# A change to a kernel

A Trainium2 kernel in raw Bass. Each change is traced through the code before it is run; then its result is given, and at the end why.

## The inputs

From the reference program:

~~~python
kernel_name = 'mk_seq_postln_d1_jaxref_r8_d2a42f'
~~~

The reference program's inputs, by name, type and shape:

~~~text
L0_attn_x: float32 [16, 256, 128]
L0_attn_Wq: float32 [128, 128]
L0_attn_Wk: float32 [32, 128]
L0_attn_Wv: float32 [32, 128]
L0_attn_Wg: float32 [32, 128]
L0_attn_Wo: float32 [128, 128]
L0_attn_q_gain: float32 [16]
L0_attn_lambda_param: float32 [16]
L0_ffn_cn_w1: float32 [128, 128]
L0_ffn_cn_b1: float32 [128]
L0_ffn_cn_w2: float32 [128, 64]
L0_ffn_cn_b2: float32 [64]
L0_ffn_cn_w3: float32 [64, 32]
L0_ffn_cn_b3: float32 [32]
L0_ffn_cn_w4: float32 [32, 1]
L0_ffn_cn_b4: float32 [1]
L0_ffn_gc_w1: float32 [128, 64]
L0_ffn_gc_b1: float32 [64]
L0_ffn_gc_w2: float32 [64, 32]
L0_ffn_gc_b2: float32 [32]
L0_ffn_gc_w3: float32 [32, 1]
L0_ffn_gc_b3: float32 [1]
L0_ffn_adaptive_range: float32 [1]
~~~

## The kernel

This version passes the check below. Parts that the changes do not touch are left out, as marked.

~~~python
import concourse.bass as bass
from concourse import mybir
from contextlib import ExitStack
F32 = mybir.dt.float32
BF16 = mybir.dt.bfloat16
I32 = mybir.dt.int32
ALU = mybir.AluOpType
ACT = mybir.ActivationFunctionType
AX = mybir.AxisListType
BATCH, SEQ, DIM = 16, 256, 128
HEADS, G, HD = 16, 4, 8
R = HEADS // G
HALF = HD // 2
T = SEQ // 128
KV = G * HD
QK = DIM + KV
PROJ = DIM + 3 * KV
SLOTS = 8
OUTROW = HALF + 1
PAD = 3 * OUTROW
VWIDTH = PAD + 32
SAFE_GAIN = 8.0
FUTURE = -1e30
CYCLES = 3
TOK = BATCH * SEQ
NEWTON = 2
ROOT_BITS = float(0x5F3759DF)
LN_EPS = 1e-5
TINY = 1e-15
RMS_EPS = 1.1920928955078125e-07
KINDS = [(0, 0), (0, 1), (1, 1)]
DIAGONAL = (0, 2)
PAIRS = G // 2
EDGE = 64
QUARTER = 32
PAST, LATE, MIDDLE = range(3)
TILES = ([(PAST, s, h) for s in range(2) for h in range(PAIRS)] + [(LATE, s, h) for s in range(2) for h in range(PAIRS)]
         + [(MIDDLE, None, None)])
TILE_BUFFER = (0, 1, 2, 0, 1, 2, 0, 1, 2)
TILE_BEFORE = (6, 7, 8, 0, 1, 2, 3, 4, 5)
MIX_PAD = OUTROW
MIX_WIDTH = MIX_PAD + 32
MIXES = 3
MIX_MIDDLE = 2
STORED_QUARTERS = ((0, 1, 2, 3), (3, 2, 1, 0))
TOKEN_QUARTERS = ((2, 1, 0, 3), (0, 1, 2, 3))
MASKS = 2 * 128 + 2 * EDGE + 128
BLOCKS = len(KINDS) * R * 2
def reach(eng, sem, n):
    if not isinstance(n, int) or n > 0:
        eng.wait_ge(sem, n)
def reach_alone(eng, sem, n, zeros_ready):
    eng.wait_ge(zeros_ready, 1)
    reach(eng, sem, n)
def block_batches(j, spread):
    c, m = divmod(j, 2)
    return [4 * c + (2 * n + m if spread else 2 * m + n) for n in range(2)]
def block_of(tile, h, j, spread):
    c, m = divmod(j, 2)
    at = h * TOK // 2 + c * 4 * SEQ
    half = tile[:, at:at + 4 * SEQ]
    if spread:
        return half.rearrange("p (a m n) -> p m a n", a=2, m=2)[:, m, :, :]
    return half.rearrange("p (m a n) -> p m a n", a=2, m=2)[:, m, :, :]
def enters_spread(u):
    return u // 2 % 2 == 1
def leaves_spread(u):
    return not enters_spread(u)
def block_kernel(nc, A, out):
    ctx = ExitStack()
    with ctx:
        def sb(name, shape, dt=F32):
            return ctx.enter_context(nc.sbuf_tensor(name, shape, dt))
        def ps(name, shape, dt=F32):
            return ctx.enter_context(nc.psum_tensor(name, shape, dt))
        def sem(name):
            return ctx.enter_context(nc.semaphore(name))
# ... lines 78 to 119 left out
        NQ = T * R * 2 * G
        NK = T * 2 * G
# ... lines 122 to 149 left out
        X = sb("X", [128, TOK])
        Y = sb("Y", [128, TOK])
# ... lines 152 to 191 left out
        S = [ps(f"S{i}", [128, 2, R * 128]) for i in range(3)]
        O = ps("O", [128, R * 128])
        M = ps("M", [128, 512])
        MB, MA, MC = S[2][:, 0, :], S[2][:, 1, :], M[:, :]
        Z_BANKS = (MB, MA, O[:, :], MC)
        BACK_BANKS = (S[1][:, 0, :], S[1][:, 1, :], S[0][:, 0, :], S[0][:, 1, :], MB, MA, O[:, :], MC)
        def back_chunk(f, t):
            bank = BACK_BANKS[0 if f == 7 and t >= 2 else f]
            return bank[:, t * 128:(t + 1) * 128]
        TURN_BANKS = (O[:, :].bitcast(BF16), S[2][:, 1, :].bitcast(BF16))
        KEY_BANK = S[2][:, 0, :].bitcast(BF16)
        MAX_BANKS = (S[1][:, 0, :], S[1][:, 1, :])
        MAX_TURN_BANKS = tuple(bank.bitcast(BF16) for bank in MAX_BANKS)
# ... lines 205 to 220 left out
        exp_done = [sem(f"exp_done_{n}") for n in range(len(TILES))]
        pv_done = [sem(f"pv_done_{m}") for m in range((len(TILES) + 1) // 2)]
        h1_done = [sem(f"h1_done{c}") for c in range(2)]
        gelu1_done = [sem(f"gelu1_done{c}") for c in range(2)]
# ... lines 225 to 243 left out
        def cycles(half_cycle):
            for u in range(2, 2 * CYCLES):
                half_cycle(u, u % 2)
        @block.sync
        def _(sp):
# ... lines 249 to 258 left out
            def load_projected(n, p):
                src = A["xT"][n + 2]
                sp.wait_ge(n_["proj_done"], n + 1)
                sp.dma_start(xT_in[p][:, :], src).then_inc(xT_loaded[p], 16)
            def load_residual(n, p):
                res = A["x"][n + 2].rearrange("(t p) d -> p t d", p=128)
                sp.wait_ge(n_["summed_done"], n + 1)
                sp.dma_start(x_res[p][:, :, :], res).then_inc(res_loaded[p], 16)
            def swap_halves(u, j):
                h = u % 2
                to, of = block_of(Y, h, j, leaves_spread(u)), block_of(X, h, j, leaves_spread(u))
                sp.wait_ge(X_done[j], u + 1)
                sp.dma_start(to[0:64], of[64:128]).then_inc(Y_loaded[h][j], 16)
                sp.dma_start(to[64:128], of[0:64]).then_inc(Y_loaded[h][j], 16)
            def swap_first(start, count):
                at = slice(start, start + 512)
                to_low, to_high, of_low, of_high = Y[0:64, at], Y[64:128, at], X0[0:64, at], X0[64:128, at]
                sp.wait_ge(n_["X0_ready"], count * 2)
                reach(sp, n_["first_Y_loaded"], (count - 1) * 32)
                sp.dma_start(to_low, of_high).then_inc(n_["first_Y_loaded"], 16)
                sp.dma_start(to_high, of_low).then_inc(n_["first_Y_loaded"], 16)
            def turn_parts(b):
                p = b % 2
                sp.wait_ge(n_["parts_ready"], b + 1)
                if b >= 2:
                    sp.wait_ge(scores_done[len(TILES) - 1], b - 1)
                sp.dma_start(qk[p][:, :, :], parts[:, :, :, :].rearrange("p u s d -> p (u s d)"), transpose=True)\
                  .then_inc(n_["qk_turned"], 16)
# ... lines 287 to 292 left out
            def load_weights(part):
                for dst, name in loads[3 * part:3 * part + 3]:
                    sp.dma_start(dst, A[name]).then_inc(n_["ffn_loaded"], 16)
# ... lines 296 to 298 left out
            for s in range(BATCH - 2):
                if s + 2 < BATCH - 2:
                    load_projected(s + 2, s % 2)
                if s >= 5 and s % 2 == 1:
                    swap_first(512 * (s // 2 - 2), s // 2 - 1)
                if s == 4:
# ... lines 305 to 328 left out
        def _(pe):
            def project(b, p, half_b):
                reach(pe, n_["qkvg_ready"], b)
                reach(pe, n_["summed_done"], b - 3)
                pe.wait_ge(xT_loaded[p], (half_b + 1) * 16)
                for t in range(T):
                    mm = pe.matmul(M[:, t * PROJ:(t + 1) * PROJ], xT_in[p][:, t * 128:(t + 1) * 128], w_proj[:, :],
                                   start=True, stop=True)
                mm.then_inc(n_["proj_done"], 1)
            def turn_queries(b, t, parts_in="parts_ready", turned="turned", banks=TURN_BANKS):
                if parts_in is not None:
                    pe.wait_ge(n_[parts_in], b + 1)
                bank = banks[t]
                for n in range(R * 2):
                    u = (t * R * 2 + n) * G
                    mm = pe.transpose(bank[:, n * 128:(n + 1) * 128],
                                      parts[:, u:u + G, :, :].rearrange("p u s d -> p (u s d)"), ident16[:, :])
                mm.then_inc(n_[f"q{t}_{turned}"], 1)
            def turn_first_keys():
                for n in range(T * 2):
                    u = NQ + n * G
                    mm = pe.transpose(KEY_BANK[:, n * 128:(n + 1) * 128],
                                      parts[:, u:u + G, :, :].rearrange("p u s d -> p (u s d)"), ident16[:, :])
                mm.then_inc(n_["k_turned"], 1)
            def keep_awake(count):
                pe.wait_ge(n_["warm_ready"], 1)
                for _ in range(count):
                    pe.matmul(S[0][:, 0, :], warm[:, 0:128], warm[:, :], start=True, stop=True)
            def operands_turned(b):
                if isinstance(b, int) and b == 0:
                    pe.wait_ge(n_["k_ready"], 2)
                    pe.wait_ge(n_["q0_ready"], 1)
                    pe.wait_ge(n_["q1_ready"], 2)
                else:
                    pe.wait_ge(n_["qk_turned"], b * 16)
            def past_operands_turned(b):
                if isinstance(b, int) and b == 0:
                    pe.wait_ge(n_["k_ready"], 1)
                    pe.wait_ge(n_["q1_ready"], 1)
                else:
                    pe.wait_ge(n_["qk_turned"], b * 16)
            def group_rows(g):
                return slice(32 * g, 32 * g + 32)
            def blocks_for_maximum(b, p):
                operands_turned(b)
                reach(pe, exp_done[7], b)
                for k, (kt, qt) in enumerate(KINDS):
                    for n in range(R * 2):
# ... lines 377 to 380 left out
                        for g in range(G):
# ... lines 382 to 385 left out
                            mm = pe.matmul(cols, qT[p][group_rows(g), qt, r, s, :], kT[p][group_rows(g), kt, s, :],
                                           start=True, stop=k not in DIAGONAL)
                            if k in DIAGONAL:
                                mm = pe.matmul(cols, ident16[:, :], future16[:, qt, :], start=False, stop=True)
# ... lines 390 to 392 left out
            def halves(t):
                return slice(EDGE * t, EDGE * t + EDGE)
            def quarters(p, rows, t, s):
                return qT[p][rows, t, :, s, :].rearrange("p r (e n) -> p e r n", e=4)
            def past_scores(p, bank, s, h):
                for j in range(2):
                    rows = group_rows(2 * h + j)
                    q = qT[p][rows, 1, :, s, :].rearrange("p r (e n) -> p r e n", e=4)[:, :, ::-1, :]
                    mm = pe.matmul(bank[:, j, :], kT[p][rows, 0, s, :], q, start=True, stop=True)
                return mm
            def late_quarter(p, n, e):
                _, s, h = TILES[n]
                for t in range(T):
                    at = t * 256 + e * 128
                    for j in range(2):
                        rows = group_rows(2 * h + j)
                        pe.matmul(S[TILE_BUFFER[n]][:, j, at:at + 128], kT[p][rows, t, s, :],
                                  quarters(p, rows, t, s)[:, 1 - e if t else 2 + e],
                                  start=e == 0 and t == 0, stop=False, skip_group_check=True)
            def first_quarter(p, n):
                _, s, h = TILES[n]
# ... lines 414 to 429 left out
            def middle_part(p, n, h):
                for s in range(2):
                    for t in range(T):
                        for j in range(2):
                            rows = group_rows(2 * h + j)
                            at = (2 * h + s) * 128
                            pe.matmul(S[TILE_BUFFER[n]][halves(t), j, at:at + 128], kT[p][rows, t, s, halves(t)],
                                      quarters(p, rows, t, s)[:, 1 + t], start=s == 0, stop=False, skip_group_check=True)
            def middle_mask(n, h):
                for j in range(2):
                    rows = halves(j)
                    quarter = ident16[rows, EDGE * j:EDGE * j + QUARTER].rearrange("p (o n) -> p o n", o=1)\
                        .broadcast_to([EDGE, 2 * R, QUARTER])
                    mm = pe.matmul(S[TILE_BUFFER[n]][:, j, h * 256:(h + 1) * 256], middle16[rows, :], quarter,
                                   start=False, stop=True, skip_group_check=True)
                return mm
            def bank_free(b, n):
                before = TILE_BEFORE[n]
                if before < n:
                    pe.wait_ge(exp_done[before], b + 1)
                else:
                    reach(pe, exp_done[before], b)
            def past_pair(b, p, n, general):
                if n == 0:
                    past_operands_turned(b)
                    if general:
                        pe.wait_ge(n_["q0_ready_max"], b + 1)
                        pe.wait_ge(n_["q1_ready_max"], b + 1)
                for m in (n, n + 1):
                    _, s, h = TILES[m]
                    if m == 2 and isinstance(b, int) and b == 0:
                        pe.wait_ge(n_["q1_ready"], 2)
                    bank_free(b, m)
                    past_scores(p, S[TILE_BUFFER[m]], s, h).then_inc(scores_done[m], 1)
            def late_pair(b, p, n):
                for m in (n, n + 1):
                    bank_free(b, m)
                for m in (n, n + 1):
                    late_quarter(p, m, 0)
                for m in (n, n + 1):
                    first_quarter(p, m)
                for m in (n, n + 1):
                    late_quarter(p, m, 1)
                for m in (n, n + 1):
                    late_mask(m)
            def middle_half(b, p, n, h):
                if h == 0:
                    bank_free(b, n)
                else:
                    pe.wait_ge(n_["middle_half_done"], b + 1)
                middle_part(p, n, h)
                middle_mask(n, h).then_inc(scores_done[n] if h == 1 else n_["middle_half_done"], 1)
            def weigh(b, p, m):
                if m == 0:
                    pe.wait_ge(n_["values_ready"], b + 1)
                    reach(pe, n_["o_turned"], b)
                if m == 2:
                    pe.wait_ge(n_["mixed_ready"], b + 1)
                for n in (2 * m, 2 * m + 1):
                    if n < len(TILES):
                        pe.wait_ge(exp_done[n], b + 1)
                s = m % 2
                if m < 2:
                    at = PAD - OUTROW * (2 + s)
                    for g in range(G):
                        mm = pe.matmul(O[32 * g:32 * g + 32, :], values[p][:, 0, g, s, at:at + 32], probs_past[:, s, g, :],
                                       start=m == 0, stop=False)
                elif m < 4:
                    for t in range(T):
                        for e in range(2):
                            to = 3 if e == 1 else 2 * t
                            for g in range(G):
                                if e == 1:
                                    at = PAD - OUTROW * (2 * t + s)
                                    weights = values[p][:, t, g, s, at:at + 32]
                                else:
                                    at = MIX_PAD - OUTROW * s
                                    weights = mixed[p][:, t, g, s, at:at + 32]
                                mm = pe.matmul(O[32 * g:32 * g + 32, :].rearrange("p (r n) -> p r n", r=R)[:, :, QUARTER * to:QUARTER * to + QUARTER],
                                               weights, probs_late[:, s, g, t * 256 + e * 128:t * 256 + e * 128 + 128],
                                               start=False, stop=False)
                else:
                    for s in range(2):
                        at = MIX_PAD - OUTROW * s
                        for g in range(G):
                            mm = pe.matmul(O[32 * g:32 * g + 32, :].rearrange("p (r n) -> p r n", r=R)[:, :, QUARTER:2 * QUARTER],
                                           mixed[p][:, MIX_MIDDLE, g, s, at:at + 32], probs_middle[:, g % 2, g // 2, s, :],
                                           start=False, stop=s == 1)
                mm.then_inc(pv_done[m], 1)
            def output_projection(b, project_more, bank=M):
                pe.wait_ge(n_["w_out_step_done"], 3)
                pe.wait_ge(n_["headsT_ready"], b + 1)
                reach(pe, n_["X0_ready"], b - 1)
                if project_more:
                    pe.wait_ge(n_["qkvg_ready"], b + 4)
                for t in range(T):
                    mm = pe.matmul(bank[:, t * 128:(t + 1) * 128], headsT[:, t * 128:(t + 1) * 128], w_out[:, :],
                                   start=True, stop=True)
                mm.then_inc(n_["projected"], 1)
            def turn_x1(b, project_more, bank=M):
                pe.wait_ge(n_["x1_ready"], b + 1)
                reach(pe, n_["summed_done"], b + 2 if not isinstance(b, int) or b < BATCH - 1 else BATCH)
                if project_more:
                    pe.wait_ge(n_["qkvg_ready"], b + 6)
                for t in range(T):
                    mm = pe.transpose(bank[:, t * 128:(t + 1) * 128], x1[:, t, :], ident[:, :])
                mm.then_inc(n_["x1_turned"], 1)
            def attend(b, p, half_b, general):
                first, last = (isinstance(b, int) and b == n for n in (0, BATCH - 1))
                project_more = not last and not (isinstance(b, int) and b == BATCH - 2)
                if last:
                    weigh(b - 1, 1 - p, 3)
                    weigh(b - 1, 1 - p, 4)
                past_pair(b, p, 0, general)
                if not first:
                    if not last:
                        weigh(b - 1, 1 - p, 3)
                        weigh(b - 1, 1 - p, 4)
                else:
                    if not general:
                        turn_queries(0, 0)
                    project(2, 0, 1)
                    pe.wait_ge(n_["k_ready"], 2)
                past_pair(b, p, 2, general)
                if project_more and not first:
                    project(b + 2, p, half_b + 1)
                if first:
                    operands_turned(0)
                weigh(b, p, 0)
                late_pair(b, p, 4)
                if not isinstance(b, int) or b >= 3:
                    turn_x1(b - 3, project_more)
                weigh(b, p, 1)
                late_pair(b, p, 6)
                weigh(b, p, 2)
                middle_half(b, p, 8, 0)
                middle_half(b, p, 8, 1)
                if not first:
                    output_projection(b - 1, project_more)
                if general and not last:
                    blocks_for_maximum(b + 1, 1 - p)
            def attention(general):
                keep_awake(4)
                pe.wait_ge(n_["ident16_ready"], 2)
                pe.wait_ge(n_["first_parts_ready"], 3)
                turn_first_keys()
                turn_queries(0, 1, None)
                if general:
                    turn_queries(0, 0)
                    blocks_for_maximum(0, 0)
                batches(pe, lambda b, p, half_b: attend(b, p, half_b, general))
            keep_awake(6)
            pe.wait_ge(n_["w_proj_loaded"], 16)
            project(0, 0, 0)
            keep_awake(2)
            project(1, 1, 0)
            pe.wait_ge(n_["bounded_ready"], 1)
            is_bounded = pe.value_load(bounded[0:1, 0:1], min_val=0, max_val=1)
            keep_awake(4)
            with pe.If(is_bounded < 1):
                attention(True)
            with pe.Else():
                attention(False)
            def dense1(u, h, first, *blocks):
                for j in blocks:
                    c = j // 2
                    if u == 0:
                        pe.wait_ge(exp_done[6 + c], BATCH)
                    elif c == 0:
                        pe.wait_ge(gelu2_done[j], u)
                    else:
                        pe.wait_ge(gelu1_done[1], u)
                    if not first:
                        pe.wait_ge(X_done[j], u - 1)
                    elif u == 1:
                        pe.wait_ge(n_["X0_ready"], (10, 12, BATCH, BATCH)[j])
                    mm = pe.matmul(S[c][:, j % 2, :], cn_w1[:, :], block_of(X0 if first else X, h, j, enters_spread(u)),
                                   start=True, stop=True)
                    if j % 2 == 1:
                        mm.then_inc(h1_done[c], 1)
            def dense2(u, c):
                pe.wait_ge(gelu1_done[c], u + 1)
                pe.wait_ge(gelu1_done[0], u + 1)
                bank = S[0][:, c, :]
                for j in range(2):
                    mm = pe.matmul(bank[64 * j:64 * j + 64, :], cn_w2[:, :], h1[:, (2 * c + j) * 512:(2 * c + j + 1) * 512],
                                   start=True, stop=True)
                mm.then_inc(h2_done[c], 1)
            def dense3(u):
                for c in range(2):
                    pe.wait_ge(gelu2_done[c], u + 1)
                for j in range(2):
                    reach(pe, tanh_done[j], u)
                for c in range(2):
                    for half in range(2):
# ... lines 625 to 656 left out
            def half_cycle(u, h):
                dense1(u, h, False, 0)
                dense3(u - 1)
                dense1(u, h, False, 1)
                spread_z(u - 1)
                dense1(u, h, False, 2, 3)
                dense2(u, 0)
                dense2(u, 1)
            def chunk(tile, f, t):
                return block_of(tile, f // 4, f % 4, True)[:, t // 2, t % 2 * 128:t % 2 * 128 + 128]
            def turn_sums(f):
                pe.wait_ge(X_done[f], 2 * CYCLES - 1)
                pe.wait_ge((gelu1_done[1], gelu1_done[1], gelu2_done[0], gelu2_done[1])[f], 2 * CYCLES)
                for t in range(4):
                    mm = pe.transpose(back_chunk(f, t), chunk(X, f, t), ident[:, :])
                mm.then_inc(n_["turned_back"], 1)
            def turn_states(f):
                pe.wait_ge(tanh_done[f - 4], 2 * CYCLES)
                if f == 7:
                    pe.wait_ge(n_["result_ready"], 1)
                for t in range(4):
                    fresh = t == 0 or f == 7 and t == 2
                    pe.matmul(back_chunk(f, t), chunk(X0, f, t), ident[:, :], start=fresh, stop=False)
                    pe.matmul(back_chunk(f, t), chunk(X, f, t), ident[:, :], start=False, stop=False)
            def turn_product(f):
                pe.wait_ge(n_["gain_diag_ready"], 1)
                pe.wait_ge(cY_done[f - 4], 2 * CYCLES)
                for t in range(4):
                    whole = t == 3 or f == 7 and t == 1
                    mm = pe.matmul(back_chunk(f, t), cY[:, f - 4, t * 128:(t + 1) * 128], gain_diag[:, :], start=False, stop=whole)
                mm.then_inc(n_["turned_back"], 1)
            last_b = BATCH - 1
            weigh(last_b, last_b % 2, 3)
            weigh(last_b, last_b % 2, 4)
            pe.wait_ge(n_["ffn_loaded"], 16 * FFN_LOADS)
            dense1(0, 0, True, 0, 1)
# ... lines 693 to 716 left out
            turn_sums(1)
            spread_z(5)
            turn_sums(2)
            turn_sums(3)
            turn_states(4)
            turn_states(5)
            for f in range(4, 8):
                turn_product(f)
                if f < 6:
                    turn_states(f + 2)
        @block.scalar
        def _(act):
            def copy_projection(b, p):
                act.wait_ge(n_["proj_done"], b + 1)
                reach(act, n_["values_ready"], b - 1)
                act.activation(qkvg[p][:, :, :].rearrange("p t c -> p (t c)"), M[:, 0:T * PROJ], ACT.Copy)\
                   .then_inc(n_["qkvg_ready"], 1)
            def keep_x1(b, bank=M):
                at = b * SEQ
                act.wait_ge(n_["x1_turned"], b + 1)
                act.activation(X0[:, bass.ds(at, SEQ)], bank[:, 0:SEQ], ACT.Copy, accum_out=xsum[:, bass.ds(b, 1)])\
                   .then_inc(n_["X0_ready"], 1)
            def gate_tanh(b, p):
                act.wait_ge(n_["qkvg_ready"], b + 1)
                act.activation(gate[p][:, :, :], qkvg[p][:, :, QK + KV:PROJ], ACT.Tanh, scale=0.5)\
                   .then_inc(n_["gate_ready"], 1)
            def square_heads(b, p):
                act.wait_ge(n_["qkvg_ready"], b + 1)
                reach(act, n_["sum_sq_done"], b)
                act.activation(square[:, :, :], qkvg[p][:, :, 0:QK], ACT.Square).then_inc(n_["square_done"], 1)
            def exponentials(b, n):
                kind, s, h = TILES[n]
                act.wait_ge(scores_done[n], b + 1)
                if n % 2 == 0:
                    reach(act, pv_done[n // 2], b)
                if kind == MIDDLE:
                    dst = probs_middle[:, :, :, :, :].rearrange("p j h s n -> p j (h s n)")
                else:
                    dst = (probs_past if kind == PAST else probs_late)[:, s, 2 * h:2 * h + 2, :]
                act.activation(dst, S[TILE_BUFFER[n]][:, :, :], ACT.Exp).then_inc(exp_done[n], 1)
            def attend(b, p, half_b):
                project_more = not isinstance(b, int) or b < BATCH - 2
                exponentials(b, 0)
                exponentials(b, 1)
                exponentials(b, 2)
                if project_more:
                    copy_projection(b + 2, p)
                    square_heads(b + 2, p)
                exponentials(b, 3)
                exponentials(b, 4)
                if not isinstance(b, int) or b >= 3:
                    keep_x1(b - 3)
                exponentials(b, 5)
                exponentials(b, 6)
                exponentials(b, 7)
                if project_more:
                    gate_tanh(b + 2, p)
                exponentials(b, 8)
            act.dma_start(gain[:, 0:HEADS], A["gain"]).then_inc(n_["gain_loaded"], 16)
            act.dma_start(trig[:, :, :, :], A["trig"]).then_inc(n_["trig_loaded"], 16)
            for b in range(2):
                copy_projection(b, b)
                square_heads(b, b)
                gate_tanh(b, b)
            act.wait_ge(n_["ident_future_loaded"], 32)
            act.activation(ident16[:, :], ident[:, :], ACT.Copy).then_inc(n_["ident16_ready"], 1)
            act.activation(masks16[:, :], future_in[:, :], ACT.Copy).then_inc(n_["ident16_ready"], 1)
            FIRST_QUERIES, FIRST_KEYS = slice(NQ // 2, NQ), slice(NQ, NQ + NK)
            def repeat_part(units, to, count, src):
                dst = parts[:, units, to:to + count, :]
                src = src[:, units, :].rearrange("p u (o d) -> p u o d", o=1)
                return act.activation(dst, src.broadcast_to([128, units.stop - units.start, count, HALF]) if count > 1 else src, ACT.Copy)
            act.wait_ge(n_["zeros_done"], 1)
            act.wait_ge(n_["roped_done"], 1)
            repeat_part(FIRST_QUERIES, 1, 2, roped)
            repeat_part(FIRST_KEYS, 4, 2, roped).then_inc(n_["first_parts_ready"], 1)
            act.wait_ge(n_["rest1_done"], 1)
            repeat_part(FIRST_QUERIES, 4, 1, rest1)
            repeat_part(FIRST_KEYS, 1, 1, rest1).then_inc(n_["first_parts_ready"], 1)
            keys_in = KEY_BANK[:, 0:T * 2 * 128].rearrange("p (t s n) -> p t s n", t=T, s=2)
            act.wait_ge(n_["k_turned"], 1)
            act.activation(kT[0][:, 0, :, :], keys_in[:, 0, :, :], ACT.Copy).then_inc(n_["k_ready"], 1)
            act.wait_ge(n_["q1_turned"], 1)
            for s in range(2):
                act.activation(qT[0][:, 1, :, s, :], TURN_BANKS[1].rearrange("p (r s n) -> p r s n", r=R, s=2)[:, :, s, :], ACT.Copy)\
                   .then_inc(n_["q1_ready"], 1)
            act.activation(kT[0][:, 1, :, :], keys_in[:, 1, :, :], ACT.Copy).then_inc(n_["k_ready"], 1)
            batches(act, attend)
            act.wait_ge(n_["ffn_loaded"], 16 * FFN_LOADS)
            act.mul(cn_b4[:, 1:2], cn_b4[:, 0:1], 0.5)
            act.mul(gc_b3[:, 1:2], gc_b3[:, 0:1], 0.5).then_inc(n_["biases_halved"], 1)
            act.wait_ge(n_["biases_halved"], 1)
            act.activation(gelu_warm[:, :], cn_b4[:, 0:1], ACT.Gelu)
            def global_net(h, layer):
                bank = O
                act.wait_ge(n_[f"g{layer}_done"], h + 1)
                if layer == 1:
                    act.activation(hg1[:, :], bank[0:64, 0:8], ACT.Gelu, bias=gc_b1[:, :], scale=1.0 / SEQ).then_inc(n_["hg1_ready"], 1)
                elif layer == 2:
                    act.activation(hg2[:, :], bank[0:32, 0:8], ACT.Gelu, bias=gc_b2[:, :]).then_inc(n_["hg2_ready"], 1)
                else:
                    act.activation(tanh_g[:, 8 * h:8 * h + 8], bank[:, 0:8], ACT.Tanh, bias=gc_b3[:, 1:2], scale=0.5)\
                       .then_inc(n_["tanh_g_ready"], 1)
            def gelu1(u, c):
                act.wait_ge(h1_done[c], u + 1)
                if u >= 1:
                    act.wait_ge(h2_done[c], u)
                act.activation(h1[:, c * 1024:(c + 1) * 1024], S[c][:, :, :].rearrange("p s n -> p (s n)"),
                               ACT.Gelu, bias=cn_b1[:, :]).then_inc(gelu1_done[c], 1)
            def coupling_tanh(u, *blocks):
                for j in blocks:
                    act.wait_ge(z_done[j], u + 1)
                    if u >= 1:
                        act.wait_ge(cY_done[j], u)
                    act.activation(coup[:, j, :], Z_BANKS[j], ACT.Tanh, bias=cn_b4[:, 1:2], scale=0.5).then_inc(tanh_done[j], 1)
            def gelu2(u, c):
                act.wait_ge(h2_done[c], u + 1)
                if u >= 1:
                    act.wait_ge(n_["h3_done"], u)
                act.activation(h2[:, c * 512:(c + 1) * 512], S[0][:, c, :], ACT.Gelu, bias=cn_b2[:, :])\
                   .then_inc(gelu2_done[c], 1)
            def gelu3(u):
                act.wait_ge(n_["h3_done"], u + 1)
                if u >= 1:
                    for done in z_done:
                        act.wait_ge(done, u)
                act.activation(h3[:, :].rearrange("p (j n) -> p j n", j=2), S[2][:, :, 0:256], ACT.Gelu, bias=cn_b3[:, :])\
                   .then_inc(n_["gelu3_done"], 1)
            def half_cycle(u, h):
                gelu3(u - 1)
                gelu1(u, 0)
                coupling_tanh(u - 1, 0, 1, 2)
                gelu1(u, 1)
                gelu2(u, 0)
                coupling_tanh(u - 1, 3)
                gelu2(u, 1)
            def store_normalized(f, chunks=range(4)):
                act.wait_ge(n_["f_shift_done"], f + 1)
                if f >= 4:
                    act.wait_ge(stored[f % 4], 32)
                for t in chunks:
                    a = act.activation(result[:, f % 4, t, :], back_chunk(f, t), ACT.Identity,
                                       bias=f_shift[:, f, t:t + 1], scale=f_rstd[:, f, t:t + 1])
                a.then_inc(n_["result_ready"], 1)
# ... lines 861 to 887 left out
        def _(dve):
# ... lines 889 to 899 left out
            def sum_squares(b):
                dve.wait_ge(n_["square_done"], b + 1)
                dve.tensor_reduce(sum_sq[:, :], square[:, :, :].rearrange("p t (h c) -> p (t h) c", c=HD), AX.X, ALU.add)\
                   .then_inc(n_["sum_sq_done"], 1)
# ... lines 904 to 917 left out
            def turn_by_angles(b, p):
                flat = lambda a: a.rearrange("p t h s d -> p t (h s d)")
                dve.wait_ge(n_["tables_ready"], 1)
                reach(dve, n_["rotated_done"], b)
                dve.tensor_tensor(flat(turned[:, :, :, :, :]), qkvg[p][:, :, 0:QK], flat(rope_cos[:, :, :, :, :]), ALU.mult)
                for t in range(T):
# ... lines 924 to 926 left out
            def add_rotated(b):
                flat = lambda a: a.rearrange("p t h s d -> p t (h s d)")
                dve.wait_ge(n_["turned_done"], b + 1)
                dve.tensor_tensor(rotated[:, :, :], flat(turned[:, :, :, :, :]), flat(turned2[:, :, :, :, :]), ALU.add)\
                   .then_inc(n_["rotated_done"], 1)
# ... lines 932 to 959 left out
            ROPE_PARTS = [(0, HEADS, t, t * R * 2 * G, R * 2) for t in range(T)] + [(HEADS, HEADS + G, t, NQ + t * 2 * G, 2) for t in range(T)]
            FIRST_UNITS, SECOND_UNITS, ALL_UNITS = (NQ // 2, NQ + NK), (0, NQ // 2), (0, NQ + NK)
            def normalize_queries(b, units=ALL_UNITS):
                dve.wait_ge(n_["rotated_done"], b + 1)
                dve.wait_ge(n_["rstd_ready"], b + 1)
                for lo, hi, t, at, n in ROPE_PARTS:
                    if units[0] <= at < units[1]:
                        last = dve.tensor_tensor(
                            roped[:, at:at + n * G, :].rearrange("p (n g) d -> p g n d", g=G),
                            rotated[:, t, lo * HD:hi * HD].rearrange("p (g n d) -> p g n d", g=G, d=HALF),
                            rstd[:, t, lo:hi, :].rearrange("p h s -> p (h s)").rearrange("p (g n o) -> p g n o", g=G, o=1)
                            .broadcast_to([128, G, n, HALF]), ALU.mult)
                last.then_inc(n_["roped_done"], 1)
            def split(b, units=ALL_UNITS):
                def slots(lo, n, a, b_, src):
                    dst = parts[:, a:b_, lo:lo + n, :]
                    src = src[:, a:b_, :].rearrange("p u (o d) -> p u o d", o=1)
                    return dst, (src.broadcast_to([128, b_ - a, n, HALF]) if n > 1 else src)
                A, N = units
                first, second = units == FIRST_UNITS, units == SECOND_UNITS
                Q, with_keys = min(N, NQ), N > NQ
                passes = b + 1 if first else b + 2
                dve.wait_ge(n_["roped_done"], passes)
                if isinstance(b, int) and b == 1:
                    dve.wait_ge(n_["q0_turned"], 1)
                elif not isinstance(b, int) or b > 1:
                    dve.wait_ge(n_["qk_turned"], (b - 1) * 16)
                dve.tensor_copy(*slots(0, 1, A, N, roped)).then_inc(n_["part0_done"], 1)
                if not first:
                    dve.tensor_copy(*slots(1, 2, A, Q, roped))
                if with_keys and not first:
                    dve.tensor_copy(*slots(4, 2, NQ, N, roped))
                dve.wait_ge(n_["part0_done"], passes)
                dve.tensor_tensor(rest1[:, A:N, :], roped[:, A:N, :], parts[:, A:N, 0, :], ALU.subtract).then_inc(n_["rest1_done"], 1)
                dve.wait_ge(n_["rest1_done"], passes)
                dve.tensor_copy(*slots(3, 1, A, N, rest1)).then_inc(n_["part1_done"], 1)
                if not first:
                    dve.tensor_copy(*slots(4, 1, A, Q, rest1))
                if with_keys and not first:
                    dve.tensor_copy(*slots(1, 1, NQ, N, rest1))
                dve.wait_ge(n_["part1_done"], passes)
                last = dve.tensor_tensor(parts[:, A:Q, 5, :], rest1[:, A:Q, :], parts[:, A:Q, 3, :], ALU.subtract)
                if with_keys:
                    last = dve.tensor_tensor(parts[:, NQ:N, 2, :], rest1[:, NQ:N, :], parts[:, NQ:N, 3, :], ALU.subtract)
                last.then_inc(n_["first_parts_ready" if first else "parts_ready"], 1)
            def keep_first_queries():
                dve.wait_ge(n_["q0_turned"], 1)
                dve.tensor_copy(qT[0][:, 0, :, :, :].rearrange("p r s n -> p (r s n)"), TURN_BANKS[0][:, :]).then_inc(n_["q0_ready"], 1)
            def gate_values(b, p):
                dve.wait_ge(n_["gate_ready"], b + 1)
                reach(dve, pv_done[3], b - 1)
                dve.scalar_tensor_tensor(out=values[p][:, :, :, :, PAD:PAD + HALF].rearrange("p t g s d -> p t (g s) d"),
                                         in0=gate[p][:, :, :].rearrange("p t (n d) -> p t n d", d=HALF), scalar=1.0,
                                         in1=qkvg[p][:, :, QK:QK + KV].rearrange("p t (n d) -> p t n d", d=HALF),
                                         op0=ALU.add, op1=ALU.mult)\
                   .then_inc(n_["values_ready"], 1)
            def copy_queries(b, p, t):
                dve.wait_ge(n_[f"q{t}_turned_max"], b + 1)
                dve.tensor_copy(qT[p][:, t, :, :, :].rearrange("p r s n -> p (r s n)"), MAX_TURN_BANKS[t][:, :])\
                   .then_inc(n_[f"q{t}_ready_max"], 1)
            def subtract_maximum(b, p):
                for k in range(len(KINDS)):
                    for n in range(R * 2):
                        dve.wait_ge(n_["block_scored"], b * BLOCKS + k * R * 2 + n + 1)
                        dve.tensor_reduce(block_max[:, k, n * G:(n + 1) * G], MAX_BANKS[n % 2].rearrange("p (g n) -> p g n", g=G),
                                          AX.X, ALU.max).then_inc(n_["block_max_done"], 1)
                dve.wait_ge(n_["block_max_done"], (b + 1) * BLOCKS)
                dve.tensor_scalar(row_max[:, 0:NQ // 2], block_max[:, 0, :], 1.0, None, ALU.mult)
                dve.tensor_tensor(row_max[:, NQ // 2:], block_max[:, 1, :], block_max[:, 2, :], ALU.max).then_inc(n_["max_step_done"], 1)
                dve.wait_ge(n_["max_step_done"], b * 6 + 1)
                dve.tensor_scalar(minus_max[:, :], row_max[:, :], -1.0, None, ALU.mult).then_inc(n_["max_step_done"], 1)
                slot = lambda d: parts[:, 0:NQ, 6, d]
                dve.wait_ge(n_["max_step_done"], b * 6 + 2)
                dve.tensor_copy(slot(0), minus_max[:, :]).then_inc(n_["max_step_done"], 1)
                dve.wait_ge(n_["max_step_done"], b * 6 + 3)
                dve.tensor_tensor(row_max[:, :], minus_max[:, :], slot(0), ALU.subtract).then_inc(n_["max_step_done"], 1)
                dve.wait_ge(n_["max_step_done"], b * 6 + 4)
                dve.tensor_copy(slot(1), row_max[:, :]).then_inc(n_["max_step_done"], 1)
                dve.wait_ge(n_["max_step_done"], b * 6 + 5)
                dve.tensor_tensor(minus_max[:, :], row_max[:, :], slot(1), ALU.subtract).then_inc(n_["max_step_done"], 1)
                dve.wait_ge(n_["max_step_done"], b * 6 + 6)
                dve.tensor_copy(slot(2), minus_max[:, :]).then_inc(n_["max_parts_ready"], 1)
                for t in range(T):
                    copy_queries(b, p, t)
                dve.memset(parts[:, 0:NQ, 6, 0:3], 0.0)
            def turn_outputs(b):
                for done in pv_done:
                    dve.wait_ge(done, b + 1)
                dve.transpose(turned_o[:, :, :].rearrange("p (e r) c -> p e r c", e=4), O[:, :].rearrange("p (r e n) -> p e r n", r=R, e=4))\
                   .then_inc(n_["o_turned"], 1)
            def normalize_heads(b):
                of_head = turned_o[:, :, 0:4 * OUTROW].rearrange("p n (w c) -> p n w c", c=OUTROW)
                dve.wait_ge(n_["o_turned"], b + 1)
                dve.reciprocal(rden[:, :, :], of_head[:, :, :, HALF]).then_inc(n_["rden_done"], 1)
                dve.wait_ge(n_["rden_done"], b + 1)
# ... lines 1055 to 1061 left out
            def turn_heads(b):
                dve.wait_ge(n_["heads_done"], b + 1)
                reach(dve, n_["projected"], b)
                dve.transpose(headsT[:, :], heads[:, :, :].rearrange("p t c -> p (t c)")).then_inc(n_["headsT_ready"], 1)
            def add_residual(b, p, half_b, bank=M):
                dve.wait_ge(n_["projected"], b + 1)
                dve.wait_ge(res_loaded[p], (half_b + 1) * 16)
                reach(dve, n_["x1_ready"], b)
                dve.tensor_tensor(summed[:, :, :].rearrange("p t d -> p (t d)"), bank[:, 0:T * 128],
                                  x_res[p][:, :, :].rearrange("p t d -> p (t d)"), ALU.add).then_inc(n_["summed_done"], 1)
            def output_moments(b):
                dve.wait_ge(n_["summed_done"], b + 1)
                for t in range(T):
                    last = dve.bn_stats(stats[:, t, :], summed[:, t, :])
                last.then_inc(n_["stats_done"], 1)
                reach_alone(dve, n_["stats_done"], b + 1, n_["zeros_ready"])
                for t in range(T):
                    last = dve.bn_aggr(moments[:, t, :], stats[:, t, :])
                last.then_inc(n_["moments_done"], 1)
            def normalize(b):
                dve.wait_ge(n_["ln_rstd_ready"], b + 1)
                reach(dve, n_["x1_turned"], b)
                for t in range(T):
                    last = dve.tensor_scalar(x1[:, t, :], summed[:, t, :], moments[:, t, 0:1], ln_rstd[:, t:t + 1],
                                             ALU.subtract, ALU.mult)
                last.then_inc(n_["x1_ready"], 1)
            def attend(b, p, half_b, general):
                first, second, last = (isinstance(b, int) and b == n for n in (0, 1, BATCH - 1))
                project_more = not last and not (isinstance(b, int) and b == BATCH - 2)
                if project_more:
                    rotate(b + 2, p)
                if not first:
                    normalize_heads(b - 1)
                    turn_heads(b - 1)
                if not first and not second:
                    normalize(b - 2)
                if not last:
                    gate_values(b + 1, 1 - p)
                    if general:
                        subtract_maximum(b + 1, 1 - p)
                if not first:
                    add_residual(b - 1, 1 - p, half_b - (1 - p))
                if project_more:
                    normalize_queries(b + 2)
                if not first:
                    output_moments(b - 1)
                turn_outputs(b)
                if project_more:
                    split(b + 2)
            def output_weights():
                dve.wait_ge(n_["w_out_loaded"], 64)
                dve.tensor_scalar(mix[:, 0:1], lam[:, :], sel_s[:, 1:2], sel_s[:, 0:1], ALU.mult, ALU.add)
                dve.tensor_scalar(mix[:, 1:2], lam[:, :], sel_s[:, 2:3], sel_s[:, 0:1], ALU.mult, ALU.add).then_inc(n_["w_out_step_done"], 1)
                dve.wait_ge(n_["w_out_step_done"], 1)
                dve.tensor_scalar(w_out[:, :], w_o1[:, :], mix[:, 0:1], None, ALU.mult).then_inc(n_["w_out_step_done"], 1)
                dve.wait_ge(n_["w_out_step_done"], 2)
                dve.scalar_tensor_tensor(out=w_out[:, :], in0=w_o0[:, :], scalar=mix[:, 1:2], in1=w_out[:, :],
                                         op0=ALU.mult, op1=ALU.add).then_inc(n_["w_out_step_done"], 1)
            def attention(general):
                sum_squares(0)
                estimate_root(0)
                turn_by_angles(0, 0)
                add_rotated(0)
                dve.wait_ge(n_["zeros_ready"], 1)
                gate_values(0, 0)
                sum_squares(1)
                turn_by_angles(1, 1)
                normalize_queries(0, FIRST_UNITS)
                split(0, FIRST_UNITS)
                normalize_queries(0, SECOND_UNITS)
                estimate_root(1)
                split(0, SECOND_UNITS)
                add_rotated(1)
                keep_first_queries()
                if general:
                    subtract_maximum(0, 0)
                normalize_queries(1)
                split(1)
                output_weights()
                batches(dve, lambda b, p, half_b: attend(b, p, half_b, general))
            dve.wait_ge(n_["bounded_ready"], 1)
            is_bounded = dve.value_load(bounded[0:1, 0:1], min_val=0, max_val=1)
            with dve.If(is_bounded < 1):
                attention(True)
            with dve.Else():
                attention(False)
            def coupling_gains():
                dve.wait_ge(n_["ffn_loaded"], 16 * FFN_LOADS)
                dve.tensor_scalar(global_gain[:, :], arange_in[:, :], 0.7, None, ALU.mult)
                dve.tensor_scalar(gain_raw[:, :], arange_in[:, :], 0.3, None, ALU.mult).then_inc(n_["gains_ready"], 1)
                dve.wait_ge(n_["gains_ready"], 1)
                dve.tensor_scalar(gain_tiny[:, :], gain_raw[:, :], gain_raw[:, :], TINY * TINY, ALU.mult, ALU.is_lt).then_inc(n_["gains_ready"], 1)
                dve.wait_ge(n_["gains_ready"], 2)
                dve.scalar_tensor_tensor(out=gain_kept[:, :], in0=gain_tiny[:, :], scalar=2 * TINY, in1=gain_raw[:, :],
# ... lines 1156 to 1161 left out
            def steady_ratio(h):
                at = slice(8 * h, 8 * h + 8)
                dve.wait_ge(n_["gains_ready"], 4)
                dve.wait_ge(n_["tanh_g_ready"], h + 1)
                dve.tensor_scalar(steady[:, at], tanh_g[:, at], global_gain[:, :], 0.1, ALU.mult, ALU.add).then_inc(n_["steady_done"], 1)
                dve.wait_ge(n_["steady_done"], h + 1)
                dve.tensor_scalar(ratio[:, at], steady[:, at], gain_inverse[:, :], None, ALU.mult).then_inc(n_["ratio_ready"], 1)
# ... lines 1169 to 1190 left out
            def add_states(j):
                block = lambda tile: block_of(tile, 0, j, leaves_spread(2 * CYCLES - 4))
                dve.wait_ge(X_done[j], 2 * CYCLES - 3)
                dve.tensor_tensor(block(X0), block(X0), block(X), ALU.add).then_inc(n_["sums_ready"], 1)
            def half_cycle(u, h):
                for j in range(4):
                    add_turned(u, h, j)
# ... lines 1198 to 1206 left out
            def store_last():
                for t in range(2):
                    last = dve.tensor_scalar(result[:, 3, t, :], back_chunk(7, t), f_mom[:, 7, t, 0:1],
                                             f_rstd[:, 7, t:t + 1], ALU.subtract, ALU.mult)
                last.then_inc(n_["last_ready"], 1)
            def shift_of(f):
                dve.wait_ge(n_["f_rstd_done"], f + 1)
                dve.scalar_tensor_tensor(out=f_shift[:, f, :], in0=f_mom[:, f, :, 0], scalar=-1.0, in1=f_rstd[:, f, :],
                                         op0=ALU.mult, op1=ALU.mult).then_inc(n_["f_shift_done"], 1)
# ... lines 1216 to 1254 left out
        def _(pool):
# ... lines 1256 to 1277 left out
            def root(count, mean, eps, shifted, sem_in, sem_mid, out_, sem_out):
                n = shifted.shape[-1]
                pool.wait_ge(sem_in, count)
                pool.tensor_tensor(shifted, mean, eps[:, 0:n], ALU.add).then_inc(sem_mid, 1)
                pool.wait_ge(sem_mid, count)
                pool.tensor_tensor(out_, shifted, minus_half[:, 0:n], ALU.pow).then_inc(sem_out, 1)
# ... lines 1284 to 1305 left out
            def mix_values(b, p):
                pool.wait_ge(n_["values_ready"], b + 1)
                reach(pool, pv_done[4], b - 1)
                for t in range(T):
                    at = MIX_PAD + 2 * OUTROW * t
# ... lines 1311 to 1315 left out
                last.then_inc(n_["mixed_ready"], 1)
            def attend(b, p, half_b):
                first, last = (isinstance(b, int) and b == n for n in (0, BATCH - 1))
                refine_more = not last and not (isinstance(b, int) and b == BATCH - 2)
                if refine_more:
                    refine(b + 3)
                if not last:
                    mix_values(b + 1, 1 - p)
                if not first:
                    root(b, moments[:, :, 1], ln_eps, var_eps[:, :], n_["moments_done"], n_["var_eps_done"],
                         ln_rstd[:, :], n_["ln_rstd_ready"])
# ... lines 1327 to 1341 left out
FFN_LOADS = 17
ORDER, TOKENS = ([128 * t + QUARTER * e + n for t in range(T) for e in quarters[t] for n in range(QUARTER)]
                 for quarters in (STORED_QUARTERS, TOKEN_QUARTERS))
def constants():
# ... lines 1346 to 1369 left out
    own = np.zeros((128, T, MIXES), np.float32)
    for mix, first in enumerate((3, 1, 2)):
        own[:, 0, mix] = place < first
        own[:, 1, mix] = place >= first
    return dict(ident=np.eye(128, dtype=np.float32), trig=np.ascontiguousarray(trig), sel_s=sel_s, turn_sign=turn_sign,
                future=masks, own=own)
def kernel(**inputs):
# ... lines 1377 to 1379 left out
    I = {k.replace("L0_attn_", "").replace("L0_ffn_", ""): np.asarray(v) for k, v in inputs.items()}
    x = I["x"]
    woT = np.transpose(I["Wo"]).reshape(G, R, 2, HALF, DIM)
    def by_head(a):
        return np.broadcast_to(a.reshape(G, R)[:, :, None, None], (G, R, 2, HALF)).reshape(128, 1)
    def both(half):
        return np.broadcast_to(woT[:, :, half:half + 1], (G, R, 2, HALF, DIM)).reshape(128, DIM)
    col = lambda a, n: np.tile(a.reshape(-1, 1), (n, 1))
    arrays = dict(
# ... lines 1389 to 1392 left out
        cn_w1=I["cn_w1"], cn_w2=I["cn_w2"], cn_w3=I["cn_w3"], cn_w4=np.broadcast_to(np.tile(I["cn_w4"].reshape(32, 1), (4, 1)), (128, 128)),
# ... lines 1394 to 1399 left out
    aps = {k: nc.dram_tensor(f"in_{k}", v.shape, mybir.dt.from_np(v.dtype), kind="ExternalInput").ap()
           for k, v in arrays.items()}
    out = nc.dram_tensor("out", (TOK, DIM), F32, kind="ExternalOutput").ap()
# ... lines 1403 to 1406 left out
~~~

## The check

Each version is built for the chip and then run in the instruction-level simulator with its race detector on. The run must end, and the outputs must be finite and agree with the reference within bounds. A version can fail by a data race, a semaphore race, a deadlock, NaN or inf, wrong values, a read of memory that it has not written, or a refusal by the build. The simulator fills memory that was never written with NaN and refuses most reads of bytes that still belong to an earlier tile.

## Change 1, to the kernel above

~~~diff
--- before.py
+++ after.py
@@ -538,31 +538,34 @@
                 first, last = (isinstance(b, int) and b == n for n in (0, BATCH - 1))
                 project_more = not last and not (isinstance(b, int) and b == BATCH - 2)
                 if last:
-                    weigh(b - 1, 1 - p, 3)
-                    weigh(b - 1, 1 - p, 4)
+                    for m in (3, 2, 4):
+                        weigh(b - 1, 1 - p, m)
                 past_pair(b, p, 0, general)
                 if not first:
                     if not last:
                         weigh(b - 1, 1 - p, 3)
-                        weigh(b - 1, 1 - p, 4)
+                    if project_more:
+                        project(b + 2, p, half_b + 1)
                 else:
                     if not general:
                         turn_queries(0, 0)
                     project(2, 0, 1)
                     pe.wait_ge(n_["k_ready"], 2)
                 past_pair(b, p, 2, general)
-                if project_more and not first:
-                    project(b + 2, p, half_b + 1)
+                if not first and not last:
+                    weigh(b - 1, 1 - p, 2)
+                    weigh(b - 1, 1 - p, 4)
                 if first:
                     operands_turned(0)
-                weigh(b, p, 0)
                 late_pair(b, p, 4)
                 if not isinstance(b, int) or b >= 3:
                     turn_x1(b - 3, project_more)
+                weigh(b, p, 0)
+                late_pair(b, p, 6)
+                middle_half(b, p, 8, 0)
                 weigh(b, p, 1)
-                late_pair(b, p, 6)
-                weigh(b, p, 2)
-                middle_half(b, p, 8, 0)
+                if last:
+                    weigh(b, p, 2)
                 middle_half(b, p, 8, 1)
                 if not first:
                     output_projection(b - 1, project_more)
@@ -758,19 +761,20 @@
                 project_more = not isinstance(b, int) or b < BATCH - 2
                 exponentials(b, 0)
                 exponentials(b, 1)
+                if project_more:
+                    copy_projection(b + 2, p)
                 exponentials(b, 2)
                 if project_more:
-                    copy_projection(b + 2, p)
                     square_heads(b + 2, p)
                 exponentials(b, 3)
                 exponentials(b, 4)
+                exponentials(b, 5)
                 if not isinstance(b, int) or b >= 3:
                     keep_x1(b - 3)
-                exponentials(b, 5)
                 exponentials(b, 6)
-                exponentials(b, 7)
                 if project_more:
                     gate_tanh(b + 2, p)
+                exponentials(b, 7)
                 exponentials(b, 8)
             act.dma_start(gain[:, 0:HEADS], A["gain"]).then_inc(n_["gain_loaded"], 16)
             act.dma_start(trig[:, :, :, :], A["trig"]).then_inc(n_["trig_loaded"], 16)
@@ -1007,7 +1011,7 @@
                 dve.tensor_copy(qT[0][:, 0, :, :, :].rearrange("p r s n -> p (r s n)"), TURN_BANKS[0][:, :]).then_inc(n_["q0_ready"], 1)
             def gate_values(b, p):
                 dve.wait_ge(n_["gate_ready"], b + 1)
-                reach(dve, pv_done[3], b - 1)
+                reach(dve, pv_done[2], b - 1)
                 dve.scalar_tensor_tensor(out=values[p][:, :, :, :, PAD:PAD + HALF].rearrange("p t g s d -> p t (g s) d"),
                                          in0=gate[p][:, :, :].rearrange("p t (n d) -> p t n d", d=HALF), scalar=1.0,
                                          in1=qkvg[p][:, :, QK:QK + KV].rearrange("p t (n d) -> p t n d", d=HALF),
@@ -1105,9 +1109,9 @@
                     normalize_queries(b + 2)
                 if not first:
                     output_moments(b - 1)
-                turn_outputs(b)
                 if project_more:
                     split(b + 2)
+                turn_outputs(b)
             def output_weights():
                 dve.wait_ge(n_["w_out_loaded"], 64)
                 dve.tensor_scalar(mix[:, 0:1], lam[:, :], sel_s[:, 1:2], sel_s[:, 0:1], ALU.mult, ALU.add)
~~~

### Trace

**Step 1. Hunks in order.**
- PE `attend`, opening: on the last batch, `weigh` of batch b-1 runs as m = 3, 2, 4. In other batches, `weigh(b-1, 1-p, 3)` stays after the first past pair, and `project(b+2)` moves ahead of `past_pair(b, p, 2, ...)` (bank M, `proj_done`).
- PE `attend`, middle: `weigh(b-1, ., 2)` and `(4)` follow the second past pair. `weigh(b, p, 0)` follows `turn_x1`, `weigh(b, p, 1)` sits between the middle halves, and `weigh(b, p, 2)` is issued in its own batch only when `last`. This touches O, `values`, `mixed`, `probs_*`, `pv_done`, `mixed_ready`, `o_turned`.
- ACT `attend`: `copy_projection` moves before `exponentials(b, 2)`, `keep_x1` after 5, `gate_tanh` before 7.
- DVE `gate_values`: waits `pv_done[2]` instead of `pv_done[3]`.
- DVE `attend`: `split(b + 2)` runs before `turn_outputs(b)`.

**Step 2. PE order of the weighing.** For a middle b the PE issues tiles 0,1; W(b-1,3); project(b+2); tiles 2,3; W(b-1,2); W(b-1,4); tiles 4,5; turn_x1(b-3); W(b,0); tiles 6,7; middle half 0; W(b,1); middle half 1; output_projection(b-1). Per batch the order is 0, 1, 3, 2, 4. For b=0 only W(0,0) and W(0,1) run. In batch 15 the order is W(14,3), W(14,2), W(14,4), then W(15,0), W(15,1), W(15,2), and the tail issues W(15,3), W(15,4). No part is lost or doubled.

**Step 3. Does O still accumulate correctly?** `start=m == 0` opens each of the four quadrants, and `stop` falls on m = 4. m=0 is still first and 4 last, so swapping 2 and 3 only reorders additions. W(b,0) keeps `reach(pe, n_["o_turned"], b)`, and W(b-1,4) precedes it, so `turn_outputs(b-1)` can be met first. This closes.

**Step 4. Can the ACT and PE waits form a cycle?**
- exp(b,4) needs `pv_done[2]` >= b, given by W(b-1,2), which needs exp 4 and 5 of b-1, all earlier on ACT.
- exp(b,6) and exp(b,8) likewise need W(b-1,3) and W(b-1,4), both issued before tiles 6 and 8.
- `copy_projection(b+2)` needs `proj_done` b+3. Its project now precedes tile 2 on PE, and the copy precedes exp 2 on ACT.
- That project waits `qkvg_ready` b+2 and `summed_done` b-1, both products of iteration b-1.
- `keep_x1(b-3)` comes after exp 5. `turn_x1` is issued after tiles 4,5 and before tiles 6,7.

No cycle appears.

**Step 5. Bank M.** `project(b+2)` waits `summed_done` >= b-1, so `add_residual(b-2)` has read M. The `output_projection(b-2)` it read waited `X0_ready` >= b-3, so `keep_x1(b-4)` was finished too. `turn_x1(b-3)` waits `qkvg_ready` >= b+3, which covers the moved copy. M stays ordered.

**Step 6. DVE reorder.** `split(b+2)` waits `qk_turned` >= (b+1)*16. `turn_parts(b+1)` needs `parts_ready` b+2, from `split(b+1)` in DVE iteration b-1, and `scores_done[8]` >= b, from PE iteration b-1. Neither needs `turn_outputs(b)`. In the other direction, `turn_outputs(b)` needs W(b,4) in PE iteration b+1, which needs `qk_turned` (b+1)*16. That is available. No deadlock.

**Step 7. Is `pv_done[2]` the right guard for `values`?** `values` is read by m = 0 to 3. The order is now 0, 1, 3, 2, so m=2 is the last reader. MATMULs complete in program order, as the Trainium skill's TensorE page states. `gate_values(b+1)` waiting `pv_done[2]` >= b therefore covers W(b-1,3) as well, and `turn_outputs(b-1)` ahead of it on DVE waited every `pv_done` >= b. Closed.

**Step 8. Who guards `mixed`?** `weigh` has
`if m == 2: pe.wait_ge(n_["mixed_ready"], b + 1)`,
while m = 3 reads `mixed[p][:, t, g, s, at:at + 32]` for e == 0 and m = 4 reads `mixed[p][:, MIX_MIDDLE, ...]`. Before the change, 2 always preceded 3 in a batch, so one wait served both later parts. Now W(b-1,3) precedes W(b-1,2). At W(b-1,3) the last `mixed_ready` wait PE passed is that of W(b-2,2), with value b-1. The writer `mix_values(b-1)` raises the count to b. Does another wait imply it?

W(b-1,3)'s own waits are `exp_done[6]` and `exp_done[7]` >= b. Those come from ACT, whose printed waits are on scores, `pv_done`, `proj_done`, `values_ready`, `sum_sq_done` and `x1_turned`. `values_ready` is what `mix_values` consumes, not what it produces.

**Step 9. Transitive routes, with b=2.** W(1,3) reads `mixed[1]`, filled by `mix_values(1, 1)` in Pool iteration 0, after `refine(3)`. Before W(1,3), PE has observed:
- `qk_turned` >= 32, hence `split(2)`, hence `normalize_queries(2)` with `rstd_ready` 3. That is `refine(2)`, one batch before the `refine(3)` Pool iteration 0 issues ahead of the mixing.
- `headsT_ready` >= 1 through `output_projection(0)`, hence DVE iteration 1 only up to `turn_heads(0)`.
- `qkvg_ready` >= 4, an ACT copy.

None follows `mix_values(1)`.

A middle trip, b=8: W(7,3) needs `mix_values(7)` of Pool iteration 6. The later Pool product of that iteration is `root(6)`, giving `ln_rstd_ready` 6, consumed by `normalize(5)` in DVE iteration 7. With `general` False, PE has seen DVE iteration 7 only through `headsT_ready` >= 7, which `turn_heads(6)` raises before `normalize(5)`. The `summed_done` wait that would follow it is in `project(10)`, after W(7,3). So nothing printed orders the pair when `general` is False.

On the last batch, W(14,3) likewise precedes W(14,2), the one that waits `mixed_ready` 15.

The bodies of `mix_values`, `refine`, `rotate` and `normalize_heads` are partly left out; with `general` False no printed wait supplies the missing edge. For b=1 the Pool prologue is left out, so W(0,3) stays undecided.

**Step 10. The reverse edge.** `mix_values(b+1)` waits `pv_done[4]` >= b. m=4 remains the last reader of `mixed`, so overwriting is guarded. Only the read after write is open. If the read came early it would meet the contents of batch b-3, or for the first use whatever initialised the buffer.

**Step 11. Probabilities.** exp(b,0) waits `pv_done[0]`, and exp(b,2) waits `pv_done[1]`. exp(b,4) and exp(b,6) wait `pv_done[2]` and `pv_done[3]`, for the s=0 and s=1 halves of `probs_late`. exp(b,8) waits `pv_done[4]`. Every delayed reader is covered.

**Step 12. Weighing.** The reordered banks, `values`, `probs_*` and waits hold. One fault stands: PE reads `mixed` in part 3 before the only wait on `mixed_ready`, which sits in part 2. Pool writes and PE reads the same SBUF bytes with no printed ordering at b=2, and with `general` False from b=2 on. Stale values are only possible, depending on timing; the unordered pair exists on every schedule. The forecast is a data race on `mixed`.

Verdict before the run: it fails with a data race (chance of passing: 6 in 100).

### Result

The version failed with a data race.

~~~text
RaceCondition: Single-core race (core 0)
READ(mixed1) without proper synchronization with prior op WRITE(mixed1) which is Pool instruction #48, but this READ is only synchronized with Pool instructions through #47.
Prior Instruction I-9004 :  PL TensorTensor wait:S[values_ready]>=2 out=[dt.float32@mixed1_set+5:[[888, 128], [37, 24], [1, 5]]] in=[dt.float32@values1_set+15:[[752, 128], [0, 3], [47, 8], [1, 5]], dt.float32@own_set:[[6, 128], [1, 3], [0, 8], [0, 5]]] op=AluOpType.mult 
Current Instruction I-4680 :  PE Matmult wait:S[exp_done_7]>=2 out=[dt.float32@O_set:[[512, 32], [128, 4], [1, 32]]] in=[dt.float32@probs_late_set+2048:[[4096, 128], [1, 128]], dt.float32@mixed1_set+37:[[888, 128], [1, 32]]] start_tensor_calc=False stop_tensor_calc=False tile_size=(128, 32) tile_position=(0, 0) 
~~~

## Trying a fix

Steps 8 and 9 found it: the `mixed1` read waiting `exp_done_7` >= 2 is part 3 of batch 1; Pool #48, waiting `values_ready` >= 2, is `mix_values(1, 1)`. Part 3 needs the `mixed_ready` wait; batch 15 still runs part 2 first, so both need it.

~~~diff
--- before.py
+++ after.py
@@ -484,5 +484,5 @@
                     pe.wait_ge(n_["values_ready"], b + 1)
                     reach(pe, n_["o_turned"], b)
-                if m == 2:
+                if m in (2, 3):
                     pe.wait_ge(n_["mixed_ready"], b + 1)
                 for n in (2 * m, 2 * m + 1):
~~~

Parts 3 and 2 now each wait for `mixed_ready` at b + 1, so whichever comes first is ordered after `mix_values(b)`, and part 4 follows both. The mixing for W(b-1,3) belongs to Pool iteration b-2 and needs `pv_done[4]` at only b-2, so no cycle appears. `pv_done[2]` still implies that Pool has read `values`. The remaining risk is a second fault behind this race, in the left-out Pool or prologue lines. Chance of passing: 88 in 100.

The patched version passed the check.

The run confirms that the two `mixed_ready` waits remove the race and that no second fault lay behind it in the simulator; the patched version was not run on a chip. The patch cures the fault: the first reader in every batch now waits until Pool has mixed that batch. The wait that comes second in a batch adds no order. No other printed place needs mending.

## Why change 1 failed

The deciding rule, from the overview page of the Trainium skill, is that engines run in parallel and unsynchronised access to the same memory is a real hazard. Before the change, PE issued parts 2, 3 and 4 in that order, so the wait in `if m == 2:` also protected the later reads. A chip could read stale or half-written mixed values in the failing version.

The trace in hindsight. Step 8 decided it, and step 9 named the very pair, W(1,3) against `mix_values(1)`. Step 9 is false in "That is `refine(2)`, one batch before the `refine(3)`". `refine(b + 3)` runs up to b = 13, giving `refine(16)`, so its argument is likely a count, and `rstd_ready` 3 is likely `refine(3)` itself; PE being synchronised through #47, right before the write, fits that. The conclusion stands, since the mixing comes after it.

Step 8's list of ACT waits omits `qkvg_ready`, which ACT raises itself, and the waits ACT passes ahead of its first batch: `ident_future_loaded`, `zeros_done`, `roped_done`, `rest1_done`, `k_turned` and `q1_turned`.

Step 9 left W(0,3) open over the unprinted Pool prologue. The message names batch 1; in the patched version part 3 of batch 0 waits as well. The first result confirms that the left-out bodies supply no ordering for the named pair.

To carry over. When consumer parts on one engine are reordered, check whether a wait attached to one part also protected later parts that read the same buffer, and whether the part now issued first still meets that wait or another one that orders it after the write.
